# Earlier start of the first cross-attention tiles inside the self-attention tail, with the matching DMA, gather and activation moves

A Trainium2 kernel in raw Bass, reviewed for correctness before it was run.

## The reference

~~~python
import numpy as np
import jax
import jax.numpy as jnp
def _softmax(x, axis=-1):
    return jax.nn.softmax(x, axis=axis)
def _gelu(x):
    return jax.nn.gelu(x, approximate=True)
def _silu(x):
    return jax.nn.silu(x)
def _sigmoid(x):
    return jax.nn.sigmoid(x)
def _layernorm(x, axis=-1, eps=1e-05):
    m = jnp.mean(x, axis=axis, keepdims=True)
    v = jnp.var(x, axis=axis, keepdims=True)
    return (x - m) / jnp.sqrt(v + eps)
def _scatter_add(tgt, idx, src, axis=0):
    return tgt.at[idx].add(src)
def _segment_sum(src, seg, n):
    return jax.ops.segment_sum(src, seg, n)
kernel_name = 'mk_decoder_postln_d1_seqx_r2_3d63c7'
def setup_inputs(seed: int=0):
    np.random.seed(seed)
    _w = jnp.asarray
    def _rec_inputs():
        import jax
        import jax.numpy as jnp
        _rk = jax.random.key(seed)
        x = 7.22e-05 + 1 * jax.random.normal(jax.random.fold_in(_rk, 1), (8, 512, 512), jnp.float32)
        _lenS = 512 - jax.random.randint(jax.random.fold_in(_rk, 7), (8,), 0, max(1, 512 // 4) + 1, jnp.int32)
        _lenS2 = 512 - jax.random.randint(jax.random.fold_in(_rk, 8), (8,), 0, max(1, 512 // 4) + 1, jnp.int32)
        _ctx_1024P = jax.random.normal(jax.random.fold_in(_rk, 11), (8, 16, 512), jnp.float32)
        _ctx_1024c = jax.random.dirichlet(jax.random.fold_in(_rk, 511), 0.3 * jnp.ones((16,), jnp.float32), (8, 512))
        _ctx_1024t = jnp.einsum('bsk,bkd->bsd', _ctx_1024c, _ctx_1024P)
        _ctx_1024t = _ctx_1024t * jax.lax.rsqrt(jnp.mean(jnp.square(_ctx_1024t)) + 1e-12) * 0.953939
        ctx_1024 = 4.13588e-05 + 0.999923 * (_ctx_1024t + 0.3 * jax.random.normal(jax.random.fold_in(_rk, 611), (8, 512, 512), jnp.float32))
        itok_Sx12_0_8189 = jax.random.randint(jax.random.fold_in(_rk, 12), (512, 12), 0, 4095, jnp.int32)
        _validS = jnp.arange(512)[None, :] < _lenS[:, None]
        _validS2 = jnp.arange(512)[None, :] < _lenS2[:, None]
        _causal = jnp.tril(jnp.ones((512, 512), dtype=bool))
        mask_Sx12_bk0 = jnp.logical_not(jnp.ones((512, 12), dtype=bool))
        return (x, ctx_1024, itok_Sx12_0_8189, mask_Sx12_bk0)
    x, ctx_1024, itok_Sx12_0_8189, mask_Sx12_bk0 = _rec_inputs()
    def _L0_attn_setup():
        import jax, jax.numpy as jnp
        import numpy as np
        import math
        B, T, E, H = (2, 1024, 512, 16)
        D = E // H
        THETA = 10000.0
        def _rope(x):
            d = x.shape[-1]
            t = x.shape[1]
            freqs = 1.0 / THETA ** (jnp.arange(0, d, 2, dtype=jnp.float32) / d)
            ang = jnp.arange(t, dtype=jnp.float32)[:, None] * freqs[None, :]
            cos = jnp.cos(ang)[None, :, None, :]
            sin = jnp.sin(ang)[None, :, None, :]
            xr = x[..., 0::2]
            xi = x[..., 1::2]
            o = jnp.stack([xr * cos - xi * sin, xr * sin + xi * cos], axis=-1)
            return o.reshape(x.shape)
        key = jax.random.key(seed)
        k1, k2, k3 = jax.random.split(key, 3)
        x = jax.random.normal(k1, (B, T, E), dtype=jnp.float32)
        W_qkv = jax.random.normal(k2, (3 * E, E), dtype=jnp.float32) * 0.02
        b_qkv = jax.random.normal(k3, (3 * E,), dtype=jnp.float32) * 0.02
        return {'x': x, 'W_qkv': W_qkv, 'b_qkv': b_qkv}
    _L0_attn_all = _L0_attn_setup()
    _L0_attn_in = {k: v for k, v in _L0_attn_all.items() if k in ('W_qkv', 'b_qkv')}
    del _L0_attn_all
    def _L0_xattn_setup():
        import jax, jax.numpy as jnp
        import numpy as np
        import math
        B, L, D, H = (2, 2048, 512, 16)
        DH = D // H
        def _build_table(seq_len):
            assert seq_len & seq_len - 1 == 0
            levels = int(math.log2(seq_len))
            max_valid = 2 * seq_len - 3
            idx = np.full((seq_len, levels), -1, dtype=np.int64)
            cm = np.zeros((seq_len, levels), dtype=bool)
            for n in range(seq_len):
                c = n
                for lvl in range(levels):
                    if lvl == 0:
                        nxt = c ^ 1
                        pair = c
                    else:
                        nxt = c // 2 + seq_len ^ 1
                        pair = c // 2 + seq_len
                    if nxt > max_valid:
                        break
                    if pair < nxt:
                        cm[n, lvl] = True
                    idx[n, lvl] = nxt
                    c = nxt
            return (idx, cm)
        rng = jax.random.key(seed)
        ks = jax.random.split(rng, 8)
        s = 0.02
        idx, cm = _build_table(L)
        return {'query': jax.random.normal(ks[0], (B, L, D), jnp.float32), 'key': jax.random.normal(ks[1], (B, L, D), jnp.float32), 'value': jax.random.normal(ks[2], (B, L, D), jnp.float32), 'Wq': jax.random.normal(ks[3], (D, D), jnp.float32) * s, 'Wk': jax.random.normal(ks[4], (D, D), jnp.float32) * s, 'Wv': jax.random.normal(ks[5], (D, D), jnp.float32) * s, 'Wo': jax.random.normal(ks[6], (D, D), jnp.float32) * s, 'bo': jax.random.normal(ks[7], (D,), jnp.float32) * s, 'idx_table': jnp.asarray(idx), 'causal_mask': jnp.asarray(cm)}
    _L0_xattn_all = _L0_xattn_setup()
    _L0_xattn_in = {k: v for k, v in _L0_xattn_all.items() if k in ('Wq', 'Wk', 'Wv', 'Wo', 'bo')}
    del _L0_xattn_all
    def _L0_ffn_setup():
        import jax, jax.numpy as jnp
        import numpy as np
        B, S, D = (4, 1024, 512)
        N_EXPERTS, EXPERT_SIZE = (16, 128)
        WIDTH = N_EXPERTS * EXPERT_SIZE
        key = jax.random.key(seed)
        k_x, k_w1, k_w2, k_g = jax.random.split(key, 4)
        x = jax.random.normal(k_x, (B, S, D), dtype=jnp.float32)
        w1 = jax.random.normal(k_w1, (D, WIDTH), dtype=jnp.float32) / np.sqrt(D).astype(np.float32)
        b1 = jnp.zeros((WIDTH,), dtype=jnp.float32)
        w2 = jax.random.normal(k_w2, (WIDTH, D), dtype=jnp.float32) / np.sqrt(WIDTH).astype(np.float32)
        b2 = jnp.zeros((D,), dtype=jnp.float32)
        return {'x': x, 'w1': w1, 'b1': b1, 'w2': w2, 'b2': b2}
    _L0_ffn_all = _L0_ffn_setup()
    _L0_ffn_in = {k: v for k, v in _L0_ffn_all.items() if k in ('w1', 'b1', 'w2', 'b2')}
    del _L0_ffn_all
    return {'x': x, 'ctx_1024': ctx_1024, 'itok_Sx12_0_8189': itok_Sx12_0_8189, 'mask_Sx12_bk0': mask_Sx12_bk0, 'L0_attn_W_qkv': _L0_attn_in['W_qkv'], 'L0_attn_b_qkv': _L0_attn_in['b_qkv'], 'L0_xattn_Wq': _L0_xattn_in['Wq'], 'L0_xattn_Wk': _L0_xattn_in['Wk'], 'L0_xattn_Wv': _L0_xattn_in['Wv'], 'L0_xattn_Wo': _L0_xattn_in['Wo'], 'L0_xattn_bo': _L0_xattn_in['bo'], 'L0_ffn_w1': _L0_ffn_in['w1'], 'L0_ffn_b1': _L0_ffn_in['b1'], 'L0_ffn_w2': _L0_ffn_in['w2'], 'L0_ffn_b2': _L0_ffn_in['b2']}
def reference(x, ctx_1024, itok_Sx12_0_8189, mask_Sx12_bk0, L0_attn_W_qkv, L0_attn_b_qkv, L0_xattn_Wq, L0_xattn_Wk, L0_xattn_Wv, L0_xattn_Wo, L0_xattn_bo, L0_ffn_w1, L0_ffn_b1, L0_ffn_w2, L0_ffn_b2):
    import jax
    import jax.numpy as jnp
    def _L0_attn_ref(x, W_qkv, b_qkv):
        import jax, jax.numpy as jnp
        import numpy as np
        import math
        B, T, E, H = (2, 1024, 512, 16)
        D = E // H
        THETA = 10000.0
        def _rope(x):
            d = x.shape[-1]
            t = x.shape[1]
            freqs = 1.0 / THETA ** (jnp.arange(0, d, 2, dtype=jnp.float32) / d)
            ang = jnp.arange(t, dtype=jnp.float32)[:, None] * freqs[None, :]
            cos = jnp.cos(ang)[None, :, None, :]
            sin = jnp.sin(ang)[None, :, None, :]
            xr = x[..., 0::2]
            xi = x[..., 1::2]
            o = jnp.stack([xr * cos - xi * sin, xr * sin + xi * cos], axis=-1)
            return o.reshape(x.shape)
        b, t, _ = x.shape
        qkv = x @ W_qkv.T + b_qkv
        qkv = qkv.reshape(b, t, 3, H, D)
        q, k, v = (qkv[:, :, 0], qkv[:, :, 1], qkv[:, :, 2])
        q = _rope(q)
        k = _rope(k)
        q = q.transpose(0, 2, 1, 3)
        k = k.transpose(0, 2, 1, 3)
        v = v.transpose(0, 2, 1, 3)
        scores = jnp.einsum('bhqd,bhkd->bhqk', q, k) / math.sqrt(D)
        w = jax.nn.softmax(scores, axis=-1)
        out = jnp.einsum('bhqk,bhkd->bhqd', w, v)
        return out.transpose(0, 2, 1, 3).reshape(b, t, E)
    def _L0_xattn_ref(query, key, value, Wq, Wk, Wv, Wo, bo, idx_table, causal_mask):
        import jax, jax.numpy as jnp
        import numpy as np
        import math
        B, L, D, H = (2, 2048, 512, 16)
        DH = D // H
        def _build_table(seq_len):
            assert seq_len & seq_len - 1 == 0
            levels = int(math.log2(seq_len))
            max_valid = 2 * seq_len - 3
            idx = np.full((seq_len, levels), -1, dtype=np.int64)
            cm = np.zeros((seq_len, levels), dtype=bool)
            for n in range(seq_len):
                c = n
                for lvl in range(levels):
                    if lvl == 0:
                        nxt = c ^ 1
                        pair = c
                    else:
                        nxt = c // 2 + seq_len ^ 1
                        pair = c // 2 + seq_len
                    if nxt > max_valid:
                        break
                    if pair < nxt:
                        cm[n, lvl] = True
                    idx[n, lvl] = nxt
                    c = nxt
            return (idx, cm)
        Bq, Lq, Dm = query.shape
        scale = 1.0 / math.sqrt(DH)
        def heads(x, W):
            return (x @ W.T).reshape(Bq, Lq, H, DH).transpose(0, 2, 1, 3)
        Q = heads(query, Wq)
        K = heads(key, Wk)
        V = heads(value, Wv)
        Ks, Vs = ([K], [V])
        while Ks[-1].shape[2] > 1:
            k, v = (Ks[-1], Vs[-1])
            Lc = k.shape[2]
            k2 = k.reshape(Bq, H, Lc // 2, 2, DH)
            v2 = v.reshape(Bq, H, Lc // 2, 2, DH)
            Ks.append(0.5 * (k2[:, :, :, 0] + k2[:, :, :, 1]))
            Vs.append(v2[:, :, :, 0] + v2[:, :, :, 1])
        flatK = jnp.concatenate(Ks, axis=2)
        flatV = jnp.concatenate(Vs, axis=2)
        nk = flatK[:, :, idx_table]
        nv = flatV[:, :, idx_table]
        self_logits = jnp.einsum('bhnd,bhnd->bhn', Q, K) * scale
        nbr_logits = jnp.einsum('bhld,bhlnd->bhln', Q, nk) * scale
        nbr_logits = jnp.where(causal_mask[None, None], -jnp.inf, nbr_logits)
        all_logits = jnp.concatenate([self_logits[..., None], nbr_logits], axis=-1)
        w = jax.nn.softmax(all_logits, axis=-1)
        all_v = jnp.concatenate([V[:, :, :, None, :], nv], axis=3)
        out = jnp.einsum('bhln,bhlnd->bhld', w, all_v)
        out = out.transpose(0, 2, 1, 3).reshape(Bq, Lq, Dm)
        return out @ Wo.T + bo
    def _L0_ffn_ref(x, w1, b1, w2, b2):
        import jax, jax.numpy as jnp
        import numpy as np
        B, S, D = (4, 1024, 512)
        N_EXPERTS, EXPERT_SIZE = (16, 128)
        WIDTH = N_EXPERTS * EXPERT_SIZE
        h = jax.nn.relu(jnp.einsum('bsd,dw->bsw', x, w1) + b1)
        return jnp.einsum('bsw,wd->bsd', h, w2) + b2
    x = _layernorm(x + _L0_attn_ref(x, L0_attn_W_qkv, L0_attn_b_qkv), axis=-1)
    x = _layernorm(x + _L0_xattn_ref(x, ctx_1024, ctx_1024, L0_xattn_Wq, L0_xattn_Wk, L0_xattn_Wv, L0_xattn_Wo, L0_xattn_bo, itok_Sx12_0_8189, mask_Sx12_bk0), axis=-1)
    x = _layernorm(x + _L0_ffn_ref(x, L0_ffn_w1, L0_ffn_b1, L0_ffn_w2, L0_ffn_b2), axis=-1)
    return x
_drawn_inputs = setup_inputs
def setup_inputs(seed=0):
    import zlib
    import numpy as np
    out = dict(_drawn_inputs(seed))
    spreads = {'L0_ffn_b1': (0.0, 0.1), 'L0_ffn_b2': (0.0, 0.1)}
    factors = {'L0_attn_W_qkv': 8.0, 'L0_attn_b_qkv': 58.064, 'L0_xattn_bo': 64.0}
    for name, (base, spread) in spreads.items():
        noise = np.random.default_rng([zlib.crc32(name.encode()), seed]).standard_normal(out[name].shape)
        drawn = base * np.exp(spread * noise) if base else spread * noise
        out[name] = jnp.asarray(drawn.astype(out[name].dtype))
    for name, factor in factors.items():
        out[name] = (out[name] * factor).astype(out[name].dtype)
    return out
~~~

## The kernel before

This version passed the check below.

Parts that the change does not touch are left out, as marked.

~~~python
import math
from contextlib import ExitStack
import numpy as np
import concourse.bass as bass
from concourse import mybir
F32 = mybir.dt.float32
F16 = mybir.dt.float16
I32 = mybir.dt.int32
U8 = mybir.dt.uint8
ALU = mybir.AluOpType
ACT = mybir.ActivationFunctionType
AX = mybir.AxisListType
P = 128
B = 8
T = 512
D = 512
H = 16
DH = D // H
TT = T // P
KC = D // P
NODES = 2 * T - 1
FLAT = 2 * T
NT = FLAT // P
LEVELS = 9
NN = 12
GN = 2
NG = NN // GN
SLOTS = 8
WIDTH = 2048
WC = WIDTH // P
EPS = 1e-5
SCALE = float(DH) ** -0.5
START = 1
HIDE = -1e30
Q_UP, K_UP = 64.0, 16.0
Q_MORE = SCALE * Q_UP / K_UP
W_UP = 64.0
ROW_SCALE = 4096.0
M_ROW = 3 * DH
KS = M_ROW + 2
GROUP = 16
QUADS = H // 4
QUAD = 4
STEPS = TT * H // 2
PER_CHUNK = STEPS // KC
E_LAG = 12
V_LAG = E_LAG + 2
ADD_LAG = E_LAG + 4
SUM_LAG = V_LAG + 7
SHARE_LAG = SUM_LAG + 1
OUT_LAG = SHARE_LAG + 1
DIVIDE_LAG = OUT_LAG + 1
PROBS_PLACE = ((0, 1, 2, 1), (2, 1, 0, 1))
TAIL = 27
STACK_DMAS = 16 * 6
NAT = 2
# ... lines 57 to 59 left out
WO_AT = WQ_AT + KC
PIECES = WO_AT + KC
PIECE_LOAD, PIECE_SPLIT, PIECE_STORE = (0, 5, 10, 15, 21), (3, 8, 13, 18, 29), (5, 10, 15, 20, 31)
EACH = len(PIECE_LOAD)
READ_CROSS, IDS_CROSS, GATHER_CROSS = 8, 16, 18
BOUNCE_NEXT = {8: 0, 15: 1, 30: 2, 31: 3}
STACK_HERE = {5: 2, 13: 3}
STACK_NEXT = {21: 0, 29: 1}
X_SPLIT, CTX_LOAD, CTX_SPLIT, X_LOAD = 0, 10, 25, 27
X1_SPLIT = {20: (0,), 22: (1,), 24: (2, 3)}
X1_STORE, X_ROWS_LOAD = (23, 26), 26
X_ROWS_BIAS = {30: (0, 1, 2), 12: (3,)}
RESIDUAL = 17
LN_STEPS = {17: (("stats", 0), ("stats", 1)), 19: (("apply", 0), ("stats", 2)),
            21: (("apply", 1), ("stats", 3)), 23: (("apply", 2), ("apply", 3))}
AUX_AT = {0: (("kv", 0),), 1: (("kv", 1),), 2: (("kv", 2), ("kv", 3)), 4: (("qk", 0),), 5: (("qk", 1), ("sum", 2)),
# ... lines 76 to 81 left out
V_FIRST = {0: (0, 1, 2, 3)}
def aux_items(d, first, last, tail=False):
    own = tuple(("v0", i) for i in V_FIRST.get(d, ())) if first else ()
    late = d < SUM_LAG
    return own + tuple(item for item in AUX_AT.get(d, ())
                       if not (last and item[0] in ("qk", "v")) and not (first and item[0] == "sum" and late)
                       and not (tail and (item[0] != "sum" or not late)))
# ... lines 89 to 123 left out
RT = TT // 2
RW = RT * P
TURNS = 6
TURN_PLACE = {("o", 0): 0, ("q", 0): 1, ("x", 0): 2, ("q", 1): 3, ("o", 1): 4, ("x", 1): 5}
LAST_PLACE = {("o", 0): 0, ("x", 0): 1, ("o", 1): 2, ("x", 1): 3}
ACT_SLOT = {("o", 0): 0, ("q", 0): 1, ("q", 1): 0, ("o", 1): 1}
OUT_AT, QUERY_AT, EXP_AT, X2_AT = (2, 10), (3, 9), (5, 13), (6, 14)
SUM_AT, SQUARE_AT, APPLY_AT = (3, 11), (4, 12), (5, 13)
Y_SQUARE_AT, Y_APPLY_AT = 1, 7
O_STEPS = 1 + NN
BIAS_STEPS = 7
DOWN = 1.0 - 2.0 ** -11 - 2.0 ** -14
KEYS_AHEAD = 2
ROW_STEPS = 2
POOL_V_GROUPS = (3, 4, 5)
DVE_V_GROUPS = tuple(g for g in range(NG) if g not in POOL_V_GROUPS)
def decoder_layer(nc, x, xT, ctxT, idx, mask, wqkvT, bqk, bv, wkT, wvT, bo, b1, b2, pieces,
                  rope, node_scale, ident_in, out):
    outer = ExitStack()
    with outer:
        def alloc(stack):
            sems = []
            def sb(name, shape, dt=F32):
                return stack.enter_context(nc.sbuf_tensor(name, shape, dt))
            def sem(name):
                sems.append(stack.enter_context(nc.semaphore(name)))
# ... lines 150 to 152 left out
        kv_flat = nc.dram_tensor("kv_flat", [B * FLAT, 2 * D], F32, kind="Internal").ap()
        parts = [nc.dram_tensor(f"pieces_{part}", [PIECES * P, D], F16, kind="Internal").ap()
                 for part in ("hi", "lo")]
        qk_dram = nc.dram_tensor("qk_dram", [KC, 2, 2, P, T], F16, kind="Internal").ap()
        x1_dram = nc.dram_tensor("x1_dram", [B, T, 2, D], F16, kind="Internal").ap()
# ... lines 158 to 175 left out
        with ExitStack() as stack:
            sb, sem, sems = alloc(stack)
            rows_ps = stack.enter_context(nc.psum_tensor("rows_ps", [P, 2, T], F32))
            e_ps = stack.enter_context(nc.psum_tensor("e_ps", [P, 2, T], F32))
            AUX = [stack.enter_context(nc.psum_tensor(f"aux{i}", [P, T], F32)) for i in range(2)]
            O = stack.enter_context(nc.psum_tensor("o_ps", [P, T], F32))
            MB = stack.enter_context(nc.psum_tensor("misc_ps", [P, T], F32))
# ... lines 183 to 276 left out
            CONSTS = 16 * 2
            LATE = 16 * 3
            FILLS = 2
            W_STAGE = [kvT[:, 0:2, :].rearrange("p a (c n) -> p (a c) n", n=D),
                       kvT[:, 2:4, :].rearrange("p a (c n) -> p (a c) n", n=D), xb[:], attn[:], attn[:]]
            Q, TURN = [rows_ps[:, 0, :], e_ps[:, 0, :]], rows_ps[:, 1, :]
            PROJ = ROW = e_ps[:, 1, :]
            HB, ACC = AUX, [O, MB]
# ... lines 285 to 311 left out
            WQ = 16 * 2
            WEIGHTS = 16 * 4
            OUT_WEIGHTS = 16 * 2
            idx_step, idx_ready, hide_ready = sem("idx_step"), sem("idx_ready"), sem("hide_ready")
            bias_step, wo_loaded = sem("bias_step"), sem("wo_loaded")
            gathered = [sem(f"gathered{i}") for i in range(SLOTS)]
            own_loaded, res_loaded = sem("own_loaded"), sem("res_loaded")
# ... lines 319 to 359 left out
            def slot(lt, g):
                return (lt * NG + g) % SLOTS
            def fills(b, lt, g):
                return b * (TT * NG // SLOTS) + (lt * NG + g) // SLOTS + 1
            def weights_ps(lt):
                return Q[lt % RT][:, 0:(NN + 1) * H].rearrange("p (n h) -> p n h", h=H)
            block = stack.enter_context(nc.Block())
            @block.sync
            def _(sp):
# ... lines 369 to 381 left out
                def load_w(j, w):
                    sp.dma_start(W_STAGE[j], w).then_inc(w_loaded[j], 16)
                def load_x1(b, lt):
                    if not is_first(b, lt):
                        before = (b, lt - RT) if lt >= RT else (b - 1, lt + RT)
                        sp.wait_ge(turn_ready, START + turn_of(*before, "q") + 1)
                        stand_alone(sp)
                    sp.dma_start(x1_in[:, lt % 2].rearrange("p k d -> p (k d)"),
                                 x1_dram[bass.ds(b, 1), lt * P:(lt + 1) * P].rearrange("a p k d -> p (a k d)"))\
                        .then_inc(x1_loaded[lt % 2], 16)
                def load_own(b, lt):
                    if not (isinstance(b, int) and b == 0 and lt == 0):
                        sp.wait_ge(o_part, START + (b * TT + lt - 1) * O_STEPS + 1)
# ... lines 395 to 408 left out
                def round_moves(b, half, ahead):
                    lt = half * RT
                    nb_, nh = next_round(b, half)
                    if ahead > 1:
                        fb, fh = next_round(nb_, nh)
                        load_x1(fb, fh * RT)
                    load_res(b, lt + 1)
                    if ahead > 0:
                        load_own(nb_, nh * RT)
                    if ahead > 1:
                        load_x1(fb, fh * RT + 1)
                    if ahead > 0:
                        load_res(nb_, nh * RT)
                        load_own(nb_, nh * RT + 1)
                    if not (isinstance(b, int) and b * 2 + half < 2):
                        store(b - 1, half)
                def cross_early(d):
                    if d == READ_CROSS:
# ... lines 427 to 430 left out
                        sp.wait_ge(x1_stored, START + 2 * 16)
                        load_x1(0, 0)
                        load_x1(0, 1)
                        sp.wait_ge(piece_stored, START + 2 * 16 * WO_AT)
                        for dst, part in zip(wq_sb, parts):
                            sp.dma_start(dst[:], chunks(part[WQ_AT * P:WO_AT * P, :])).then_inc(wq_loaded, 16)
                def cross_late(d):
                    if d == 2:
                        for s in kv_stored:
                            sp.wait_ge(s, START + 16 * B * 2 * NT // NAT)
                        load_own(0, 0)
                        for i, v in enumerate((bo, b2)):
                            sp.dma_start(bias_in[:, i, :], v.rearrange("(a n) -> a n", a=1).to_broadcast((2, D)))\
                                .then_inc(consts2, 16)
                        sp.wait_ge(piece_stored, START + 2 * 16 * PIECES)
                        for dst, part in zip(wo_sb, parts):
                            sp.dma_start(dst[:], chunks(part[WO_AT * P:PIECES * P, :])).then_inc(wo_loaded, 16)
                    if d == 15:
                        sp.wait_ge(misc_ready, START + misc_number(B, "share", 14, False, True) + 1)
                        load_res(0, 0)
                        for dst, part in zip(w1_sb, parts):
                            sp.dma_start(dst[:].rearrange("p c (n m) -> p c n m", m=D),
                                         part[0:W2_AT * P, :].rearrange("(c n p) m -> p c n m", p=P, c=KC))\
                                .then_inc(mlp_loaded, 16)
                        for dst, part in zip(w2_sb, parts):
                            sp.dma_start(dst[:], chunks(part[W2_AT * P:WQ_AT * P, :])).then_inc(mlp_loaded, 16)
                load_in(0, 0, 0)
                load_w(0, chunks(wqkvT)[:, :, 0:D])
                load_w(1, chunks(wqkvT)[:, :, D:2 * D])
                sp.dma_start(bqk_sb[:], bqk).then_inc(consts_loaded, 16)
                sp.dma_start(rope_sb[:], rope.rearrange("a p t -> p a t")).then_inc(consts_loaded, 16)
                load_w(2, chunks(wqkvT)[:, :, 2 * D:])
                load_w(3, chunks(wkT))
                load_in(0, 1, 1)
                sp.dma_start(ident[:], ident_in).then_inc(late_loaded, 16)
                sp.dma_start(scale_sb[:], node_scale).then_inc(late_loaded, 16)
                sp.dma_start(bv_sb[:], row(bv)).then_inc(late_loaded, 16)
                sp.dma_start(b1_sb[:], b1).then_inc(consts2, 16)
                def bounce_heads(b, c):
                    sp.wait_ge(lo_done, START + b * 2 * KC + 2 * c + 2)
                    stand_alone(sp)
                    sp.wait_ge(stacked[c], START + b * STACK_DMAS)
                    stand_alone(sp)
                    for k, part in enumerate((hi, lo)):
                        sp.dma_start(qk_dram[c, k].rearrange("q p t -> p q t"), part[:, c % 2, :, :])\
                            .then_inc(bounced[c % 2], 16)
                def stack_heads(b, c):
                    sp.wait_ge(bounced[c % 2], START + 32 * (2 * b + c // 2 + 1))
                    stand_alone(sp)
# ... lines 480 to 542 left out
                            load_x(b)
                        if d == X_LOAD and not last and not (isinstance(b, int) and b == B - 2):
                            load_in(b + 2, 0, 4 + 2 * b)
                    if not tail:
                        for kind, i in aux_items(STEPS - 1, first, last):
                            if kind == "tree":
                                store_tree(b, i, aux_number(b, kind, i, first, last))
                for c in range(KC):
                    if c == KC - 1:
                        sp.wait_ge(w_split, START + 4)
                        load_w(4, chunks(wvT))
                    bounce_heads(0, c)
                    stack_heads(0, c)
                load_in(1, 0, 2)
                iteration(0, first=True)
                with sp.Fori(0, (B - 4) // 2) as i:
                    iteration(2 * i + 1)
                    iteration(2 * i + 2)
                iteration(B - 3)
                iteration(B - 2)
                iteration(B - 1, last=True)
                iteration(B, tail=True)
                load_x1(0, 2)
                load_x1(0, 3)
                sp.wait_ge(x1_stored, START + 16 * B * 2)
                load_own(0, 1)
                round_moves(0, 0, 2)
                round_moves(0, 1, 2)
                round_moves(1, 0, 2)
                with sp.Fori(1, B - 2) as b:
                    round_moves(b, 1, 2)
                    round_moves(b + 1, 0, 2)
                round_moves(B - 2, 1, 2)
                round_moves(B - 1, 0, 1)
                round_moves(B - 1, 1, 0)
                store(B - 1, 0)
                store(B - 1, 1)
                for s in out_stored:
                    sp.wait_ge(s, START + 16 * B * RT)
            @block.tensor
            def _(pe):
                def take(number):
                    if not (isinstance(number, int) and number < 2):
                        pe.wait_ge(aux_free, START + number - 1)
                def bank_of(place):
                    return AUX[place % 2]
                def project(o, which, w, i):
                    f = slice(i * P, (i + 1) * P)
# ... lines 591 to 800 left out
                            turn_x2(ab, second)
                        mlp_out(b, half, c - 1)
                        if attend and c == OUT_AT[0]:
                            turn_minus_hi(ab, first, "o")
                        if attend and c == X2_AT[0]:
                            turn_minus_hi(ab, first, "x")
                        if attend and c == OUT_AT[1]:
                            turn_minus_hi(ab, second, "o")
                        if attend and c == X2_AT[1]:
                            turn_minus_hi(ab, second, "x")
                        hidden_minus_hi(b, half, c)
                    mlp_out(b, half, WC - 1)
                def cross_late(d):
                    if d == 0:
                        pe.wait_ge(max_done, START + 2 * B * STEPS)
                        pe.wait_ge(minus_ready, START + 4)
                        turn_query(0, 0)
                    if d == 2:
                        pe.wait_ge(wq_loaded, START + WQ)
                        project_query(0, 0)
                    if d == 3:
                        turn_query(0, 1)
                    if d == 13:
                        pe.wait_ge(e_done, START + B * STEPS)
                        project_query(0, 1)
                for i in range(2 * KC):
                    if i == 0:
                        pe.wait_ge(in_split, START + 1)
                    if i < 2:
                        pe.wait_ge(w_split, START + i + 1)
                    take(i)
                    project(bank_of(i), 0, i % 2, i // 2)
                pe.wait_ge(filled, START + FILLS)
                pe.wait_ge(late_loaded, START + LATE)
                pe.wait_ge(pad_filled, START + 1)
                iteration(0, 0, first=True)
                with pe.Fori(0, (B - 4) // 2) as i:
                    iteration(2 * i + 1, 1)
                    iteration(2 * i + 2, 0)
                iteration(B - 3, 1)
                iteration(B - 2, 0)
                iteration(B - 1, 1, last=True)
                iteration(B, 0, tail=True)
                pe.wait_ge(aux_free, START + aux_number(B, "sum", 3, False, False, True) + 1)
                pe.wait_ge(misc_free, START + misc_number(B, "out", 15, False, True) + 1)
                pe.wait_ge(quad_copied, START + B * QUADS)
                pe.wait_ge(wo_loaded, START + OUT_WEIGHTS)
                pe.wait_ge(bias_step, START + BIAS_STEPS)
                turn_out(0, 0)
                turn_minus_hi(0, 0, "o")
# ... lines 851 to 869 left out
            def _(act):
# ... lines 871 to 979 left out
                def copy_o(b, lt):
                    act.wait_ge(o_part, START + (b * TT + lt + 1) * O_STEPS)
                    act.activation(o_sb[:, lt % 2, :], ROW[:], ACT.Copy).then_inc(o_copied, 1)
                def exponentials(b, lt):
                    act.wait_ge(shifted, START + b * TT + lt + 1)
                    act.activation(weights[:].rearrange("p n h -> p (n h)"),
# ... lines 986 to 1028 left out
                def mlp(b, half, attend, more):
# ... lines 1030 to 1035 left out
                    for c in range(WC):
# ... lines 1037 to 1044 left out
                        if attend and c == EXP_AT[0]:
                            exponentials(ab, second)
                        if attend and c == SUM_AT[0]:
                            x2_sum(ab, first)
# ... lines 1049 to 1058 left out
                        if more and c == EXP_AT[1]:
                            exponentials(qb, qh * RT)
                        if attend and c == SUM_AT[1]:
                            x2_sum(ab, second)
# ... lines 1063 to 1074 left out
                                       bias=b1_sb[:, c:c + 1]).then_inc(h_ready, 1)
                        if attend and c + 1 == OUT_AT[0]:
                            copy_o(ab, first)
                        if attend and c + 1 == OUT_AT[1]:
                            copy_o(ab, second)
                def cross_early(d):
                    if d == IDS_CROSS:
                        act.activation(minus_one[:], ident[:], ACT.Copy, scale=-1.0).then_inc(minus_ready, 1)
                        act.activation(minus_up[:], ident[:], ACT.Copy, scale=-W_UP).then_inc(minus_ready, 1)
                        act.activation(plus_one[:], ident[:], ACT.Copy).then_inc(minus_ready, 1)
                        act.activation(plus_up[:], ident[:], ACT.Copy, scale=W_UP).then_inc(minus_ready, 1)
                def cross_late(d):
                    if d == 1:
                        turned_query(0, 0)
                    if d == 4:
                        turned_query(0, 1)
                    if d == 12:
                        act.wait_ge(consts2, START + CONSTS2)
                        act.activation(b1_down[:], b1_sb[:], ACT.Copy, scale=DOWN).then_inc(bias_step, 1)
                        act.activation(bias_in[:], bias_in[:], ACT.Copy, scale=W_UP).then_inc(bias_step, 1)
                        act.wait_ge(bias_step, START + 3)
                        act.activation(bias_hi[:], bias_in[:], ACT.Copy).then_inc(bias_step, 1)
                    if d == 15:
                        act.wait_ge(piece_stored, START + 2 * 16 * PIECES)
                        exponentials(0, 0)
                    if d == 18:
                        copy_o(0, 0)
                        turned_out(0, 0)
                        x2_sum(0, 0)
                        x2_square(0, 0)
                iteration(0, 0, first=True)
                with act.Fori(0, (B - 4) // 2) as i:
                    iteration(2 * i + 1, 1)
                    iteration(2 * i + 2, 0)
                iteration(B - 3, 1)
                iteration(B - 2, 0)
                iteration(B - 1, 1, last=True)
                iteration(B, 0, tail=True)
                turned_query(0, RT)
                exponentials(0, 1)
                x2_apply(0, 0)
                turned_x2(0, 0)
                turned_query(0, RT + 1)
                copy_o(0, 1)
                turned_out(0, 1)
                x2_sum(0, 1)
                x2_square(0, 1)
                exponentials(0, RT)
                x2_apply(0, 1)
                turned_x2(0, 1)
                mlp(0, 0, True, True)
                for b in range(0, B - 2):
                    mlp(b, 1, True, True)
                    mlp(b + 1, 0, True, True)
                mlp(B - 2, 1, True, True)
                mlp(B - 1, 0, True, False)
                mlp(B - 1, 1, False, False)
                copy_acc(B - 1, 1)
                y_square(B - 1, 1)
                y_apply(B - 1, 1)
            @block.vector
            def _(dve):
                dve.memset(ones[:], 1.0).then_inc(filled, 1)
                dve.memset(ones_rows[:], 1.0).then_inc(bias_step, 1)
                dve.memset(k_stack[M_ROW:KS, :, :], ROW_SCALE).then_inc(filled, 1)
                def split_w(j):
                    dve.wait_ge(w_hi_done, START + j + 1)
                    dve.scalar_tensor_tensor(out=w_lo[:, j], in0=W_STAGE[j], scalar=W_UP, in1=w_hi[:, j],
                                             op0=ALU.mult, op1=ALU.subtract).then_inc(w_split, 1)
                swap = [i ^ 1 for i in range(32)]
                def rotate(b, i, number):
                    n, qk, c = b * 2 * KC + i, i % 2, i // 2
                    cos, sin = rope_sb[:, 0, :], rope_sb[:, 1, :]
# ... lines 1148 to 1172 left out
                def iteration(b, first=False, last=False, tail=False):
                    for d in range(TAIL if tail else STEPS):
# ... lines 1175 to 1228 left out
                        if not first:
                            for what, t in LN_STEPS.get(d, ()):
                                (norm_stats if what == "stats" else norm_apply)(b - 1, t)
                def key_sums(b, lt, groups):
                    n = b * TT + lt
                    q = Q[lt % RT][:]
                    dve.wait_ge(q_ready, START + n + 1)
                    def multiply(g):
                        if g < NG:
                            dve.wait_ge(gathered[slot(lt, g)], (16 * GN) * fills(b, lt, g))
                            kk = nb[:, slot(lt, g), :, 0:D]
# ... lines 1240 to 1244 left out
                    def reduce(g):
                        dve.wait_ge(k_mul, START + n * (NG + 1) + g + 1)
                        if g < NG:
                            dve.tensor_reduce(logits[:, lt % 2, g * GN:(g + 1) * GN, :],
                                              nb[:, slot(lt, g), :, 0:D].rearrange("p n (h d) -> p n h d", h=H),
# ... lines 1250 to 1258 left out
                def shift(b, lt):
                    n = b * TT + lt
                    lg = logits[:, lt % 2]
                    dve.wait_ge(k_sum, START + n * (NG + 1) + NG + 1)
                    dve.tensor_tensor(lg[:, 0:NN, :], lg[:, 0:NN, :],
                                      hide[:, lt, :].unsqueeze(2).to_broadcast([P, NN, H]), ALU.add)\
# ... lines 1265 to 1268 left out
                    dve.tensor_tensor(lg, lg, top[:].unsqueeze(1).to_broadcast([P, NN + 1, H]), ALU.subtract)\
                        .then_inc(shifted, 1)
                def normalise(b, lt):
                    n = b * TT + lt
                    dve.wait_ge(exp_done, START + n + 1)
# ... lines 1274 to 1280 left out
                    dve.tensor_tensor(weights[:], weights[:], shares, ALU.mult).then_inc(weights_ready, 1)
                def values(b, lt):
                    n = b * TT + lt
                    w_ps = weights_ps(lt)
# ... lines 1285 to 1289 left out
                        dve.tensor_tensor(vv, vv, w, ALU.mult).then_inc(v_mul_dve, 1)
                    def accumulate(g, k):
                        dve.wait_ge(o_part, START + n * O_STEPS + 1 + g * GN + k)
                        dve.tensor_tensor(ROW[:], ROW[:], nb[:, slot(lt, g), k, D:2 * D], ALU.add).then_inc(o_part, 1)
                    multiply(0)
                    if not (isinstance(b, int) and b == 0 and lt == 0):
                        dve.wait_ge(x2_summed, START + n)
                    dve.tensor_tensor(ROW[:].rearrange("p (h d) -> p h d", h=H),
                                      own[:, D:2 * D].rearrange("p (h d) -> p h d", h=H),
                                      w_ps[:, NN, :].unsqueeze(2).to_broadcast([P, H, DH]), ALU.mult)\
                        .then_inc(o_part, 1)
                    for g in range(NG):
                        if g in POOL_V_GROUPS:
                            dve.wait_ge(v_mul_pool, START + n * len(POOL_V_GROUPS) + POOL_V_GROUPS.index(g) + 1)
                        else:
                            dve.wait_ge(v_mul_dve, START + n * len(DVE_V_GROUPS) + DVE_V_GROUPS.index(g) + 1)
                        accumulate(g, 0)
                        if g + 1 in DVE_V_GROUPS:
                            multiply(g + 1)
                        accumulate(g, 1)
                def attention(b, half, more, begun=False):
                    for lt in tiles(half)[begun:]:
                        key_sums(b, lt, tuple(range(KEYS_AHEAD, NG + 1)))
                        shift(b, lt)
                        if more or lt % RT == 0:
                            nb_, nl = next_tile(b, lt)
                            key_sums(nb_, nl, tuple(range(KEYS_AHEAD)))
                        normalise(b, lt)
                        values(b, lt)
                def cross_early(d):
                    if d == IDS_CROSS:
                        dve.wait_ge(idx_loaded, START + 16 * 2)
                        dve.tensor_copy(idx_f[:], idx_in[:]).then_inc(idx_step, 1)
                        dve.wait_ge(idx_step, START + 1)
                        dve.tensor_scalar(idx_t[:], idx_f[:], 0.0, float(NODES), ALU.is_lt, ALU.mult).then_inc(idx_step, 1)
                        dve.wait_ge(idx_step, START + 2)
                        dve.tensor_tensor(idx_f[:], idx_f[:], idx_t[:], ALU.add).then_inc(idx_step, 1)
                        dve.wait_ge(idx_step, START + 3)
                        dve.tensor_scalar(idx_f[:], idx_f[:], 0.0, float(NODES - 1), ALU.max, ALU.min).then_inc(idx_step, 1)
                        dve.tensor_scalar(hide[:], mask_in[:].bitcast(U8), HIDE, None, ALU.mult).then_inc(hide_ready, 1)
                def cross_late(d):
                    if d == 5:
                        key_sums(0, 0, (0, 1))
                    if d == 7:
                        key_sums(0, 0, (2, 3))
                    if d == 9:
                        key_sums(0, 0, (4, 5, 6))
                    if d == 14:
                        dve.wait_ge(hide_ready, START + 1)
                        shift(0, 0)
                    if d == 15:
                        dve.wait_ge(bias_step, START + 4)
                        dve.tensor_tensor(bias_lo[:], bias_in[:], bias_hi[:], ALU.subtract).then_inc(bias_step, 1)
                        dve.wait_ge(xb_ready, START + B * TT)
                        dve.tensor_scalar(bias_rows[:], bias_hi[:], ident[0:2, 0:1], None, ALU.mult).then_inc(bias_step, 1)
                        dve.wait_ge(bias_step, START + 6)
                        dve.scalar_tensor_tensor(out=bias_rows[:], in0=bias_lo[:], scalar=ident[0:2, 1:2],
                                                 in1=bias_rows[:], op0=ALU.mult, op1=ALU.add).then_inc(bias_step, 1)
                        key_sums(0, 1, (0, 1))
                    if d == 16:
                        normalise(0, 0)
                    if d == 17:
                        values(0, 0)
                split_w(0)
                split_w(1)
                dve.wait_ge(consts_loaded, START + CONSTS)
                for i in range(2 * KC):
                    if i == 4:
                        split_w(2)
                    if i == 7:
                        split_w(3)
                    rotate(0, i, i)
                iteration(0, first=True)
                with dve.Fori(0, (B - 4) // 2) as i:
                    iteration(2 * i + 1)
                    iteration(2 * i + 2)
                iteration(B - 3)
                iteration(B - 2)
                iteration(B - 1, last=True)
                iteration(B, tail=True)
                attention(0, 0, True, begun=True)
                attention(0, 1, True)
                attention(1, 0, True)
                for b in range(1, B - 1):
                    attention(b, 1, True)
# ... lines 1375 to 1377 left out
            def _(pool):
# ... lines 1379 to 1415 left out
                def iteration(b, first=False, last=False, tail=False):
                    for d in range(TAIL if tail else STEPS):
# ... lines 1418 to 1450 left out
                        if last:
                            cross_early(d)
                def gather(b, i):
                    if i >= TT * NG:
                        b, i = b + 1, i - TT * NG
                    lt, g = i // NG, i % NG
                    if not (isinstance(b, int) and b == 0 and i < SLOTS):
                        pool.wait_ge(o_part, START + summed(b, i - SLOTS))
# ... lines 1459 to 1465 left out
                def summed(b, i):
                    if i < 0:
                        b, i = b - 1, i + TT * NG
                    return b * (TT * O_STEPS) + i // NG * O_STEPS + 1 + GN * (i % NG + 1)
                def next_rows(b, first, end, step):
                    n = b * ROW_STEPS + step
# ... lines 1472 to 1507 left out
                AHEAD = SLOTS - NG
                def attention(b, half_, more, begun=False):
                    early = isinstance(b, int) and b == 0
                    for lt in tiles(half_)[begun:]:
                        weight_values(b, lt, POOL_V_GROUPS[:-1])
                        if more and lt >= TT - 2:
                            next_rows(b, *((0, 1, 0) if lt == TT - 2 else (1, TT, 1)))
                        for k, i in enumerate(range((lt + 1) * NG + AHEAD, (lt + 2) * NG + AHEAD)):
                            if more or i < TT * NG:
                                gather(b, i)
                            if k == 1:
                                weight_values(b, lt, POOL_V_GROUPS[-1:])
                        if lt % RT == 0 and not early:
                            y_rstds(b - 1, half_)
                        x2_rstd_of(b, lt)
                def cross_early(d):
                    if d == GATHER_CROSS:
                        pool.wait_ge(idx_step, START + 4)
                        pool.tensor_copy(idx_rows[:], idx_f[:]).then_inc(idx_ready, 1)
                        pool.wait_ge(idx_ready, START + 2)
                        pool.wait_ge(aux_ready, START + aux_number(B - 1, "kv", 2 * KC - 1, False, True) + 1)
                        for s in kv_stored:
                            pool.wait_ge(s, START + 16 * 2 * NT // NAT)
                    if GATHER_CROSS < d <= GATHER_CROSS + SLOTS:
                        gather(0, d - GATHER_CROSS - 1)
                def cross_late(d):
                    if d == 17:
                        weight_values(0, 0, POOL_V_GROUPS)
                    if d == 18:
                        gather(0, NG + AHEAD)
                        gather(0, NG + AHEAD + 1)
                split(0, 0)
                pool.wait_ge(w_split, START + 2)
                pool.memset(kvT[:, :, FLAT - 1:FLAT], 0.0).then_inc(pad_filled, 1)
                for i in range(2 * KC):
                    if i == 6:
                        split(1, 1)
                    low_part(i, i)
                pool.wait_ge(late_loaded, START + LATE)
                pool.wait_ge(pad_filled, START + 1)
                pool.wait_ge(rstd_part, START + 1)
                iteration(0, first=True)
                with pool.Fori(0, (B - 4) // 2) as i:
                    iteration(2 * i + 1)
                    iteration(2 * i + 2)
                iteration(B - 3)
                iteration(B - 2)
                iteration(B - 1, last=True)
                iteration(B, tail=True)
                for i in range(NG + AHEAD + 2, 2 * NG + AHEAD):
                    gather(0, i)
                for s in kv_stored:
                    pool.wait_ge(s, START + 16 * B * 2 * NT // NAT)
                x2_rstd_of(0, 0)
                attention(0, 0, True, begun=True)
                attention(0, 1, True)
                attention(1, 0, True)
                for b in range(1, B - 1):
                    attention(b, 1, True)
                    attention(b + 1, 0, True)
                attention(B - 1, 1, False)
                for half_ in range(2):
                    y_rstds(B - 1, half_)
def rope_tables():
    freq = np.float32(1.0) / np.float32(10000.0) ** (np.arange(0, DH, 2, dtype=np.float32) / np.float32(DH))
    ang = (np.arange(T, dtype=np.float32)[:, None] * freq[None, :]).astype(np.float64)
    d = np.arange(P) % DH
    cos, sin = np.cos(ang)[:, d // 2].T, np.sin(ang)[:, d // 2].T * np.where(d % 2 == 0, -1.0, 1.0)[:, None]
    return np.stack([cos * K_UP, sin * K_UP]).astype(np.float32)
def node_scales():
    s, at, n = np.ones(FLAT, np.float32), T, T // 2
    for level in range(1, LEVELS + 1):
        s[at:at + n] = 0.5 ** level
        at, n = at + n, n // 2
    return np.ascontiguousarray(s.reshape(NT, P).T)
def kernel(x, ctx_1024, itok_Sx12_0_8189, mask_Sx12_bk0, L0_attn_W_qkv, L0_attn_b_qkv, L0_xattn_Wq, L0_xattn_Wk,
# ... lines 1584 to 1601 left out
    args = [nc.dram_tensor(k, v.shape, mybir.dt.from_np(v.dtype), kind="ExternalInput").ap() for k, v in arrays.items()]
    out = nc.dram_tensor("out", (B, T, D), F32, kind="ExternalOutput").ap()
# ... lines 1604 to 1607 left out
~~~

## The change

The last self-attention steps leave engines idle, so the change pulls the beginning of the cross-attention phase further into the tail. Tile 0's shift, exponentials, normalisation and value sums run from step 12 to step 14, and tile 1's key sums are spread over steps 12 to 21. The loads of `own` and `x1_in` and gathers 10 to 13, for tiles 1 and 2, move from after the tail to steps 15 and 18, and gathers 8 and 9 move from step 18 to step 15. After the tail, `exponentials(0, RT)` is placed behind the second x2 apply, so that the MLP can start sooner.

~~~diff
--- before.py
+++ after.py
@@ -453,8 +453,12 @@
                                          part[0:W2_AT * P, :].rearrange("(c n p) m -> p c n m", p=P, c=KC))\
                                 .then_inc(mlp_loaded, 16)
                         for dst, part in zip(w2_sb, parts):
                             sp.dma_start(dst[:], chunks(part[W2_AT * P:WQ_AT * P, :])).then_inc(mlp_loaded, 16)
+                    if d == 18:
+                        load_own(0, 1)
+                        load_x1(0, 2)
+                        load_x1(0, 3)
                 load_in(0, 0, 0)
                 load_w(0, chunks(wqkvT)[:, :, 0:D])
                 load_w(1, chunks(wqkvT)[:, :, D:2 * D])
                 sp.dma_start(bqk_sb[:], bqk).then_inc(consts_loaded, 16)
@@ -561,12 +565,9 @@
                 iteration(B - 3)
                 iteration(B - 2)
                 iteration(B - 1, last=True)
                 iteration(B, tail=True)
-                load_x1(0, 2)
-                load_x1(0, 3)
                 sp.wait_ge(x1_stored, START + 16 * B * 2)
-                load_own(0, 1)
                 round_moves(0, 0, 2)
                 round_moves(0, 1, 2)
                 round_moves(1, 0, 2)
                 with sp.Fori(1, B - 2) as b:
@@ -819,9 +820,9 @@
                         pe.wait_ge(wq_loaded, START + WQ)
                         project_query(0, 0)
                     if d == 3:
                         turn_query(0, 1)
-                    if d == 13:
+                    if d == 12:
                         pe.wait_ge(e_done, START + B * STEPS)
                         project_query(0, 1)
                 for i in range(2 * KC):
                     if i == 0:
@@ -1093,12 +1094,12 @@
                         act.activation(b1_down[:], b1_sb[:], ACT.Copy, scale=DOWN).then_inc(bias_step, 1)
                         act.activation(bias_in[:], bias_in[:], ACT.Copy, scale=W_UP).then_inc(bias_step, 1)
                         act.wait_ge(bias_step, START + 3)
                         act.activation(bias_hi[:], bias_in[:], ACT.Copy).then_inc(bias_step, 1)
-                    if d == 15:
                         act.wait_ge(piece_stored, START + 2 * 16 * PIECES)
                         exponentials(0, 0)
                     if d == 18:
+                        act.wait_ge(bias_step, START + BIAS_STEPS)
                         copy_o(0, 0)
                         turned_out(0, 0)
                         x2_sum(0, 0)
                         x2_square(0, 0)
@@ -1118,11 +1119,11 @@
                 copy_o(0, 1)
                 turned_out(0, 1)
                 x2_sum(0, 1)
                 x2_square(0, 1)
-                exponentials(0, RT)
                 x2_apply(0, 1)
                 turned_x2(0, 1)
+                exponentials(0, RT)
                 mlp(0, 0, True, True)
                 for b in range(0, B - 2):
                     mlp(b, 1, True, True)
                     mlp(b + 1, 0, True, True)
@@ -1308,9 +1309,10 @@
                             multiply(g + 1)
                         accumulate(g, 1)
                 def attention(b, half, more, begun=False):
                     for lt in tiles(half)[begun:]:
-                        key_sums(b, lt, tuple(range(KEYS_AHEAD, NG + 1)))
+                        if not begun:
+                            key_sums(b, lt, tuple(range(KEYS_AHEAD, NG + 1)))
                         shift(b, lt)
                         if more or lt % RT == 0:
                             nb_, nl = next_tile(b, lt)
                             key_sums(nb_, nl, tuple(range(KEYS_AHEAD)))
@@ -1333,24 +1335,28 @@
                     if d == 7:
                         key_sums(0, 0, (2, 3))
                     if d == 9:
                         key_sums(0, 0, (4, 5, 6))
-                    if d == 14:
+                    if d == 12:
                         dve.wait_ge(hide_ready, START + 1)
                         shift(0, 0)
-                    if d == 15:
+                        key_sums(0, 1, (0, 1))
+                    if d == 14:
+                        normalise(0, 0)
+                        values(0, 0)
                         dve.wait_ge(bias_step, START + 4)
                         dve.tensor_tensor(bias_lo[:], bias_in[:], bias_hi[:], ALU.subtract).then_inc(bias_step, 1)
                         dve.wait_ge(xb_ready, START + B * TT)
                         dve.tensor_scalar(bias_rows[:], bias_hi[:], ident[0:2, 0:1], None, ALU.mult).then_inc(bias_step, 1)
                         dve.wait_ge(bias_step, START + 6)
                         dve.scalar_tensor_tensor(out=bias_rows[:], in0=bias_lo[:], scalar=ident[0:2, 1:2],
                                                  in1=bias_rows[:], op0=ALU.mult, op1=ALU.add).then_inc(bias_step, 1)
-                        key_sums(0, 1, (0, 1))
                     if d == 16:
-                        normalise(0, 0)
-                    if d == 17:
-                        values(0, 0)
+                        key_sums(0, 1, (2, 3))
+                    if d == 18:
+                        key_sums(0, 1, (4, 5))
+                    if d == 21:
+                        key_sums(0, 1, (6,))
                 split_w(0)
                 split_w(1)
                 dve.wait_ge(consts_loaded, START + CONSTS)
                 for i in range(2 * KC):
@@ -1530,13 +1536,16 @@
                             pool.wait_ge(s, START + 16 * 2 * NT // NAT)
                     if GATHER_CROSS < d <= GATHER_CROSS + SLOTS:
                         gather(0, d - GATHER_CROSS - 1)
                 def cross_late(d):
-                    if d == 17:
+                    if d == 14:
                         weight_values(0, 0, POOL_V_GROUPS)
+                    if d == 15:
+                        for i in range(NG + AHEAD, NG + AHEAD + 4):
+                            gather(0, i)
                     if d == 18:
-                        gather(0, NG + AHEAD)
-                        gather(0, NG + AHEAD + 1)
+                        for i in range(NG + AHEAD + 4, 2 * NG + AHEAD):
+                            gather(0, i)
                 split(0, 0)
                 pool.wait_ge(w_split, START + 2)
                 pool.memset(kvT[:, :, FLAT - 1:FLAT], 0.0).then_inc(pad_filled, 1)
                 for i in range(2 * KC):
@@ -1553,10 +1562,8 @@
                 iteration(B - 3)
                 iteration(B - 2)
                 iteration(B - 1, last=True)
                 iteration(B, tail=True)
-                for i in range(NG + AHEAD + 2, 2 * NG + AHEAD):
-                    gather(0, i)
                 for s in kv_stored:
                     pool.wait_ge(s, START + 16 * B * 2 * NT // NAT)
                 x2_rstd_of(0, 0)
                 attention(0, 0, True, begun=True)
~~~

## The check

The check is the build for the chip, then a run in the instruction-level simulator with its race detector on. The run must end, and the outputs must be finite and agree with the reference within bounds. The ways it can end:

A. it passes
B. a data race: two accesses to the same memory (SBUF, PSUM or DRAM) that nothing orders, a PSUM bank conflict among them
C. a semaphore race: a wait that different increments can meet, or an increment or clear that is not ordered with a wait and can change what the wait sees
D. deadlock or hang: instructions wait on each other for ever, whether the build finds the cycle, the simulator stops, or the run times out
E. NaN or inf turns up in an output or on the way
F. wrong values: finite, but they differ from the reference by more than the check allows
G. a read of memory that was never written or still holds another tile's data, or an access out of bounds
H. the build refuses the kernel: no space, an operand or instruction that the hardware rules do not allow, or a check of the builder such as low-precision accumulation
I. the chip stops the program with an error

## The review, before the run

The riskiest part is cross-engine waits inside the tail, because producer and consumer now often share one step number.

**Step 12.** PE runs `project_query(0, 1)` after `e_done >= START + B * STEPS`. The last score step has index 31, so with `E_LAG = 12` its matmul is issued at tail step 11. The exponentials appear to run at the same lag, since `ADD_LAG` and `V_LAG` follow it closely. ACT's `exponentials(0, 0)` waits on `shifted`. DVE gives that in `shift(0, 0)`, before its `key_sums(0, 1, (0, 1))` waits on `q_ready`. The chain is ACT exp → PE → DVE key sums, and DVE shift → ACT, with no cycle.

**Step 14.** DVE `values(0, 0)` waits on Pool's products. Pool's `weight_values` waits on `weights_ready`, which `normalise` has already given, and on gathers that Pool issued early. `xb_ready` reaches `B * TT` with the bias add of tile 3 at step 12, so the bias block can proceed.

**Banks.** `ROW` is `e_ps[:, 1, :]`, last read by the self-attention exponentials. DVE passed `q_ready` for tile 1 before writing it, and PE passed the full `e_done` before that increment, so the write is ordered. `Q[0]` holds the weights of tile 0, and `Q[1]` holds the query of tile 1. `TURN` is another bank.

**Gathers.** Eight slots are filled early. The rest are indices 8–11 at step 15 and 12–13 at step 18, and `attention` continues at 14. None is lost or doubled. The `o_part` thresholds above START for 8–13 are 3, 5, 7, 9, 11 and 13, all reached within `values(0, 0)`. Key groups 2–5 of tile 1 use gathers 8–11, already issued by Pool at step 15 when DVE needs them at 16 and 18. SP passed the complete `kv_stored` at step 2.

**Key-sum counts.** Tile 1 gets groups (0,1), (2,3), (4,5), (6): seven, as `n * (NG + 1) + NG + 1` expects. The `begun` call covers only tile 1, so `if not begun` skips exactly the moved groups.

**`own`.** `load_own(0, 1)` waits `o_part >= START + 1`, the instruction that reads the old V. The old K was used before it in DVE order. The load precedes key group 6 at step 21. SP first passes its step 15 wait on share 14. If DVE work for tiles 0 and 1 is done by about step 17, that wait does not need DVE to get past 21.

**`x1_in`.** `load_x1(0, 2)` and `load_x1(0, 3)` wait for the query turns issued at steps 0 and 3. Batch 0's two stores were awaited at `READ_CROSS`. Both slots were already live.

**Bias buffers.** DVE now forms `bias_lo` and `bias_rows` after `values`, so `o_part` no longer implies they are finished. The new `act.wait_ge(bias_step, START + BIAS_STEPS)` restores that before `copy_o`. The increments are one memset, three on ACT and three on DVE: seven. None of them depends on ACT step 18.

**After the tail.** `exponentials(0, RT)` now follows `x2_apply(0, 1)` and `turned_x2(0, 1)`. These need Pool's rstd for tile 1, which lies behind gathers 14–19. Those wait for at most 26 in `o_part`, the end of `values(0, 1)`. SP's `load_res(0, 1)` precedes the `load_own(0, 3)` that waits on tile 2. No cycle appears.

Arithmetic, dtypes and accumulation order are unchanged.

**Least trust:** the omitted allocations. `weights` is written from step 12 and the rest of `logits[:, 1]` during the tail. An alias with a tail buffer would race. The `piece_stored` wait was kept ahead of the exponentials, and the other moved buffers were already live. The second doubt is where `cross_late` sits relative to each engine's own work at step 12.

A 81%, B 7%, C 1%, D 6%, E 1%, F 2%, G 1%, H 1%, I 0%

Forecast: A.

## The result

The version passed the check. It also gave the right result on a Trainium2 chip.

## An earlier try

An earlier version of this change deadlocked:

~~~text
DeadlockException: Deadlock detected!
simulate(): machine quiescent with 9 timeline(s) still parked — deadlock:
  core 0 I-17217: parked on SemWait { wait: SyncWait { sync_type: semaphore, id: 155, ant_name: Some("x1_ready"), wait_mode: sem_ge_imm, wait_value: Some(31), wait_reg: None }, receive_overhead_ns: 4 }
  core 0 I-1763: parked on SemWait { wait: SyncWait { sync_type: semaphore, id: 139, ant_name: Some("x1_lo_done"), wait_mode: sem_ge_imm, wait_value: Some(31), wait_reg: None }, receive_overhead_ns: 0 }
  core 0 I-22268: parked on SemWait { wait: SyncWait { sync_type: semaphore, id: 175, ant_name: Some("own_loaded"), wait_mode: sem_ge_imm, wait_value: Some(33), wait_reg: None }, receive_overhead_ns: 7 }
  core 0 I-22270: parked on DeviceAcquire { device: Engine { engine: DVE, component: WAIT_STAGE }, role: OTHER, parts: DeviceParts { mask: 65535, mode: 0 } }
  core 0 I-22272: parked on DeviceAcquire { device: Engine { engine: DVE, component: WAIT_STAGE }, role: OTHER, parts: DeviceParts { mask: 65535, mode: 0 } }
  core 0 I-22274: parked on DeviceAcquire { device: Engine { engine: DVE, component: WAIT_STAGE }, role: OTHER, parts: DeviceParts { mask: 65535, mode: 0 } }
[cut]
~~~

From that version to this one:

~~~diff
--- before.py
+++ after.py
@@ -448,18 +448,22 @@
                     if d == 15:
                         sp.wait_ge(misc_ready, START + misc_number(B, "share", 14, False, True) + 1)
                         load_res(0, 0)
                         for dst, part in zip(w1_sb, parts):
                             sp.dma_start(dst[:].rearrange("p c (n m) -> p c n m", m=D),
                                          part[0:W2_AT * P, :].rearrange("(c n p) m -> p c n m", p=P, c=KC))\
                                 .then_inc(mlp_loaded, 16)
                         for dst, part in zip(w2_sb, parts):
                             sp.dma_start(dst[:], chunks(part[W2_AT * P:WQ_AT * P, :])).then_inc(mlp_loaded, 16)
+                    if d == 18:
+                        load_own(0, 1)
+                        load_x1(0, 2)
+                        load_x1(0, 3)
                 load_in(0, 0, 0)
                 load_w(0, chunks(wqkvT)[:, :, 0:D])
                 load_w(1, chunks(wqkvT)[:, :, D:2 * D])
                 sp.dma_start(bqk_sb[:], bqk).then_inc(consts_loaded, 16)
                 sp.dma_start(rope_sb[:], rope.rearrange("a p t -> p a t")).then_inc(consts_loaded, 16)
                 load_w(2, chunks(wqkvT)[:, :, 2 * D:])
                 load_w(3, chunks(wkT))
                 load_in(0, 1, 1)
                 sp.dma_start(ident[:], ident_in).then_inc(late_loaded, 16)
@@ -556,22 +560,19 @@
                 load_in(1, 0, 2)
                 iteration(0, first=True)
                 with sp.Fori(0, (B - 4) // 2) as i:
                     iteration(2 * i + 1)
                     iteration(2 * i + 2)
                 iteration(B - 3)
                 iteration(B - 2)
                 iteration(B - 1, last=True)
                 iteration(B, tail=True)
-                load_x1(0, 2)
-                load_x1(0, 3)
                 sp.wait_ge(x1_stored, START + 16 * B * 2)
-                load_own(0, 1)
                 round_moves(0, 0, 2)
                 round_moves(0, 1, 2)
                 round_moves(1, 0, 2)
                 with sp.Fori(1, B - 2) as b:
                     round_moves(b, 1, 2)
                     round_moves(b + 1, 0, 2)
                 round_moves(B - 2, 1, 2)
                 round_moves(B - 1, 0, 1)
                 round_moves(B - 1, 1, 0)
~~~

## Which parts matter

Each of these was run through the same check:

- the change without its part at lines 457 to 457 (from `load_in(0, 0, 0)`) of the kernel before: deadlocked ("DeadlockException: Deadlock detected! / simulate(): machine quiescent with 9 timeline(s) still parked — deadlock: /   core 0 I-17208: parked on SemWait { wait: SyncWait { sync_type: semaphore, id: 155, ant_name: Some("x1_ready"), wait_mode: sem_ge_imm, wait_value: Some(31), wait_reg: None }, receive_overhead_ns: 4 }")
- the change without its part at lines 565 to 823 (from `load_x1(0, 2)`) of the kernel before: failed with a data race ("RaceCondition: Single-core race (core 0) / WRITE(turned) without proper synchronization with prior op READ(turned) which is PE instruction #4445, but this WRITE is only synchronized with PE instructions through #4444. The current op is SDMA packets on HWDGE queue of SP (qSPDynamicHW) engines 0,1,2,3,4,5,6,7,8,9,10,11,12,13,14,15 (#638 on engine 0). / Prior Instruction I-7430 :  PE Matmult wait:S[turn_copied]>=4 out=[dt.float16@rows_ps_set+1024:[[2048, 128], [1, 128]]] in=[dt.float16@plus_one_set:[[128, 128], [1, 128]], dt.float16@turned_set:[[2048, 128],")
- the change without its part at lines 1097 to 1101 (from `if d == 15:`) of the kernel before: failed with a data race ("RaceCondition: Single-core race (core 0) / WRITE(tree) without proper synchronization with prior op READ(tree) which is DVE instruction #1194, but this WRITE is only synchronized with DVE instructions through #1193. / Prior Instruction I-22219 : DVE TensorTensor wait:S[bias_step]>=5 out=[dt.float16@tree_set+7168:[[8192, 2], [1, 1024]]] in=[dt.float32@tree_set+2048:[[4096, 2], [1, 1024]], dt.float16@tree_set+6144:[[8192, 2], [1, 1024]]] op=AluOpType.subtract  update:S[bias_step]++1")

## Why

**The `own` load decides whether the tail ends.** DVE now runs `key_sums(0, 1, (6,))` at tail step 21. Group 6 needs the second `own` load, `own_loaded >= 33`, which is START plus two DMAs.

The earlier try kept `load_own(0, 1)` after the tail, behind `sp.wait_ge(x1_stored, START + 16 * B * 2)`, and it deadlocked:

- DVE is parked on `own_loaded` 33.
- Another engine waits on `x1_ready` 31, and one waits on `x1_lo_done` 31.
- 31 is START plus 30. Seven batches give 28 tiles, and tiles 0 and 1 of the last batch give 30, if each tile increments once.
- `LN_STEPS` has `("apply", 1)` at step 21. It must stand behind the key sums in DVE order, or `x1_ready` would have moved on.
- The x1 stores come at `X1_STORE = (23, 26)`. SP could reach the late `load_own(0, 1)` only after both.

So DVE waited for a load that SP held behind stores, and the stores waited for DVE's own later apply. The report names neither SP nor the engine on `x1_ready`, it is cut, and the lines that use these two semaphores are left out of the print; SP's part is inferred from the schedule constants and the order of its loads.

In this version SP issues the load at step 18, before step 23. It waits for `o_part >= START + 1`, the first write to `ROW` in `values(0, 0)` at DVE step 14. DVE reaches that before step 21. The same wait protects the old contents: that instruction reads the old V, and the K half was used earlier in DVE order.

Leaving the step 18 block out also deadlocked. There the three loads are issued nowhere, so that run shows only that they are needed.

**The late copies had to go.** With the part at lines 565 to 823 left out, the three loads run at step 18 and again after the tail, and PE stays at step 13. The run raced: an SP DMA's write to `turned` is not ordered after a PE matmul's read of it. The row length of 2048 fp16 elements fits `x1_in` (2 × 2 × 512), so a repeated `load_x1` is the likely writer. Its `turn_ready` wait is already met the second time. The move of PE from step 13 to 12 is not tested apart from this.

**The bias buffers share `tree`.** The bias block moved from before `normalise` and `values` to after them. `copy_o` waits on `o_part`, which used to imply that the bias arithmetic was done. Now it does not, so the change adds `act.wait_ge(bias_step, START + BIAS_STEPS)`.

The run without the part at lines 1097 to 1101 raced on `tree`. The reader is DVE instruction #1194, the subtract that waits for `bias_step` 5, and the writer is ordered only through #1193. In the new order the instruction just before that subtract is the last accumulate of `values(0, 0)`, which fits an order obtained through `o_part`. That run also put `exponentials(0, 0)` back at step 15, but the numbers point to the missing wait. Seven increments meet it: one memset, three on ACT, three on DVE.

**Gathers.** Pool runs `weight_values(0, 0, POOL_V_GROUPS)` at step 14 and gathers 8 to 11 at step 15. Gather 11 needs `o_part` at START plus 9, which includes group 3, a Pool product. Put before `weight_values`, that gather would make Pool wait for itself (not run).

**Key sums.** Tile 1 gets seven groups in the tail, and `if not begun` skips only that tile. Keeping the old call would repeat groups 2 to 6 and disturb `k_mul` and `k_sum` (not run).

**Not settled.** No run isolates the later place of `exponentials(0, RT)`, the earlier `weights` and `logits` writes, or the SP wait on share 14 at step 15. The pass covers them only together.

## On a chip

The version gave the right result on a Trainium2 chip, but a right result there does not show every timing. The Trainium skill's page "DMA: Bandwidth & Descriptors" warns that two DMAs in flight on one semaphore can satisfy a wait early. By the code, `load_own(0, 1)` is issued only after an `o_part` increment that follows the use of the first load, so `own_loaded` has one of these two loads in flight at a time.

## The review in hindsight

The forecast A was right. Two steps carried it: the bias paragraph, "`o_part` no longer implies they are finished", which the race on `tree` confirms, and the `own` paragraph, which ties the load to `o_part >= START + 1`.

The `own` paragraph reaches the right conclusion but is incomplete. "The load precedes key group 6 at step 21" compares step numbers of two engines without naming the cycle the move avoids: the stores at steps 23 and 26 and the `x1_stored` wait need DVE's applies from step 21 on. `LN_STEPS`, `X1_STORE` and the old order of the SP loads show it, and the earlier try deadlocked there.

The next step is weaker still. "DVE work for tiles 0 and 1 is done by about step 17" was used to clear the wait on share 14, yet `LN_STEPS` has their applies at steps 19 and 21, and the printed lines do not tie share 14 to those tiles. The run supports the conclusion, not that argument.

The aliasing doubt under least trust named `weights` and `logits`, and no run showed such an alias. The alias that a run did show is that of the bias buffers in `tree`, and the added wait covers that race.

## What to carry to other kernels

When a consumer moves earlier on one engine, move its load on the issuing queue ahead of every wait that needs work behind the consumer on its engine, and keep the load's own wait for the last reader of the old contents. Check this in the program order of both engines, not by step labels alone. When independent work is moved behind a signal that used to cover it, find who relied on that signal and add a wait with the full count. When a load is moved, delete the old copy: its guard is already satisfied and no longer protects the buffer.
